# A change to a kernel

A Trainium2 kernel in raw Bass. Each change is traced through the code before it is run; then its result is given, and at the end why.

## The inputs

From the reference program:

~~~python
kernel_name = 'mk_dlrm_tower_d1_rec_r8_d3a3b1'
~~~

The reference program's inputs, by name, type and shape:

~~~text
r_dense_features: float32 [512, 128]
ids: int32 [512, 26]
tbl_0: float32 [12500, 128]
tbl_1: float32 [12500, 128]
tbl_2: float32 [125000, 128]
tbl_3: float32 [12500, 128]
tbl_4: float32 [1000, 128]
tbl_5: float32 [12500, 128]
tbl_6: float32 [1000, 128]
tbl_7: float32 [1250, 128]
tbl_8: float32 [1250, 128]
tbl_9: float32 [12500, 128]
tbl_10: float32 [1250, 128]
tbl_11: float32 [1000, 128]
tbl_12: float32 [12500, 128]
tbl_13: float32 [1000, 128]
tbl_14: float32 [1250, 128]
tbl_15: float32 [1250, 128]
tbl_16: float32 [12500, 128]
tbl_17: float32 [1000, 128]
tbl_18: float32 [12500, 128]
tbl_19: float32 [1250, 128]
tbl_20: float32 [1000, 128]
tbl_21: float32 [1250, 128]
tbl_22: float32 [1250, 128]
tbl_23: float32 [1250, 128]
tbl_24: float32 [1250, 128]
tbl_25: float32 [1000, 128]
W_top1: float32 [607, 512]
b_top1: float32 [512]
W_top2: float32 [512, 256]
b_top2: float32 [256]
W_top3: float32 [256, 1]
~~~

## The kernel

This version passes the check below. Lines that stand in the diff are not repeated here, as marked.

~~~python
import concourse.bass as bass
from concourse import mybir
from contextlib import ExitStack
N_TABLES = 26
NF = N_TABLES + 1
B, D = 512, 128
P = 128
TILES = B // P
H1, H2 = 512, 256
ROWS = [12500, 12500, 125000, 12500, 1000, 12500, 1000, 1250, 1250, 12500, 1250, 1000, 12500, 1000, 1250, 1250,
        12500, 1000, 12500, 1250, 1000, 1250, 1250, 1250, 1250, 1000]
SMALL = [4, 6, 11, 13, 17, 20, 25, 7, 8, 10, 14]
GATHERED = [t for t in range(N_TABLES) if t not in SMALL]
TP_ROWS = 125
SPREAD = TP_ROWS // 16 * 16
MAX_CHUNKS = max(ROWS[t] for t in SMALL) // TP_ROWS
ORDER = [0] + [t + 1 for t in GATHERED] + [t + 1 for t in SMALL]
POS_GATHERED, POS_SMALL = 1, 1 + len(GATHERED)
GROUPS = [(t, f, min(f + 4, len(GATHERED))) for t in range(TILES) for f in range(0, len(GATHERED), 4)]
GROUPS_BEFORE = [sum(g[0] < t for g in GROUPS) for t in range(TILES + 1)]
DIAGS = (NF - 1) // 2
PAIRS = DIAGS * NF
CHUNKS = 3
CHUNK = PAIRS // CHUNKS
SQ = 32
SPAN = NF + DIAGS
def pair_rows():
    rows = []
    for d in range(1, DIAGS + 1):
        for f in range(NF):
            i, j = sorted((ORDER[f], ORDER[(f + d) % NF]))
            rows.append(D + i * NF - i * (i + 1) // 2 + (j - i - 1))
    return rows
def dlrm_tower(nc, ids, ids_small, dense, tables, w_dense, w_pairs, b1, w2, b2, w3, ident_src, rownum_src, out):
    fp32, fp32r, i16, i32, u32 = (mybir.dt.float32, mybir.dt.float32r, mybir.dt.int16, mybir.dt.int32,
                                  mybir.dt.uint32)
# ... lines 37 to 48 stand in the diff
        def ps(name, shape):
            return ctx.enter_context(nc.psum_tensor(name, shape, fp32))
        def sem(name):
            return ctx.enter_context(nc.semaphore(name))
        idx = sb("idx", [P, TILES, N_TABLES], i32)
# ... lines 54 to 95 stand in the diff
        lo_done = sem("lo_done")
        hot_done = sem("hot_done")
        hot_used = sem("hot_used")
        distance_done = sem("distance_done")
        act_hot_done = sem("act_hot_done")
        act_hot_used = sem("act_hot_used")
        look_out = sem("look_out")
        turn_done = sem("turn_done")
# ... lines 104 to 110 stand in the diff
        gram_half = sem("gram_half")
        gram_out = sem("gram_out")
        picked = sem("picked")
        picked_act = sem("picked_act")
        chunk_out = sem("chunk_out")
        h1_act, h1_dve = sem("h1_act"), sem("h1_dve")
        h2_act, h2_dve = sem("h2_act"), sem("h2_dve")
        h1_done, h1_out = sem("h1_done"), sem("h1_out")
        h2_done, h2_out = sem("h2_done"), sem("h2_out")
        y_done, y_out = sem("y_done"), sem("y_out")
        stored = sem("stored")
# ... lines 122 to 129 stand in the diff
        def skewed_gram(first, end):
            whole = gram_t[:, :]
            return bass.AP(whole.tensor, whole.offset + SQ + (SQ + 1) * first,
# ... lines 133 to 142 stand in the diff
        group = sum(len(e) for e in EARLY)
        def rows_until(end):
            nonlocal group
            steps = [("rows", n) for n in range(group, end)]
            group = max(group, end)
            return steps
        def gram_pieces(t, first, end):
            return [("gram", (t, i)) for i in range(first, end)]
        def hidden1_pieces(t, first, end):
            return [("hidden1", (t, m)) for m in range(first, end)]
        STEPS = gram_pieces(0, 0, 3) + [("dense", 0)] + gram_pieces(0, 3, 6) + [("dense", 1)] + gram_pieces(0, 6, 8)
        STEPS += rows_until(GROUPS_BEFORE[2] + 1) + gram_pieces(1, 0, 3) + [("pairs", 0)]
        STEPS += rows_until(GROUPS_BEFORE[2] + 2) + hidden1_pieces(0, 0, 2) + gram_pieces(1, 3, 5)
        STEPS += hidden1_pieces(0, 2, 4) + gram_pieces(1, 5, 8) + [("hidden2", 0)]
        STEPS += rows_until(GROUPS_BEFORE[2] + 3) + [("pairs", 1), ("output", 0)] + rows_until(GROUPS_BEFORE[3])
        STEPS += hidden1_pieces(1, 0, 2) + gram_pieces(2, 0, 3) + hidden1_pieces(1, 2, 4) + gram_pieces(2, 3, 6)
        STEPS += [("hidden2", 1)] + gram_pieces(2, 6, 8) + [("dense", 2)] + rows_until(GROUPS_BEFORE[3] + 1)
        STEPS += [("output", 1), ("pairs", 2)] + rows_until(GROUPS_BEFORE[3] + 2)
        STEPS += hidden1_pieces(2, 0, 4) + rows_until(GROUPS_BEFORE[4] - 1)
# ... lines 162 to 168 stand in the diff
                   turn_ps[:, (JOB["pairs", last_t] + 1) % 2, 0:P]]
        block = ctx.enter_context(nc.Block())
# ... lines 171 to 209 stand in the diff
            sp.wait_ge(y_out, TILES)
            sp.dma_start(out.rearrange("b o -> o b"), y[:]).then_inc(stored, 16)
            sp.wait_ge(stored, 16)
        @block.gpsimd
        def _(pool):
            nc.gpsimd.memset(pairs[:], 1.0).then_inc(ones_done, 1)
            pool.wait_ge(idx_in, 16)
            for n, (t, f0, f1) in enumerate(GROUPS):
                for f in range(f0, f1):
                    tab = GATHERED[f]
                    nc.gpsimd.indirect_dma_start(
                        rows[:, t, f, :], None, tables[tab][:, :],
                        bass.IndirectOffsetOnAxis(ap=idx[:, t, tab:tab + 1].bitcast(u32), axis=0),
                    ).then_inc(rows_in[n], 16)
# ... lines 224 to 237 stand in the diff
                for f in range(f0, f1):
                    last = nc.tensor.transpose(turn_ps[:, job % 2, (f - f0) * P:(f - f0 + 1) * P],
                                               rows[:, t, f, :], ident[:])
                last.then_inc(turn_done, 1)
            def product(k, c, part, first, last):
                if c < chunks(k) - ACT_CHUNKS[k]:
                    n = HOTS_BEFORE[k] + c
                    pe.wait_ge(hot_done, n + 1)
                    one_hot, used = hot[:, n % HOTS, :], hot_used
                else:
# ... lines 248 to 269 stand in the diff
                            product(k, c, hi, c == 0, False)
                            product(k, c, lo, False, c == chunks(k) - 1)
# ... lines 272 to 280 stand in the diff
                    for j in range(P // SQ):
                        b = t * P + j * SQ + s
                        last = nc.tensor.matmul(gram_ps[t % 2][j * SQ:j * SQ + NF, s * SQ:s * SQ + NF],
                                                feat[:, b, :], feat[:, b, :], start=True, stop=True)
                if piece == GRAM_PIECES - 1:
                    last.then_inc(gram_done, 1)
            def turn_pairs(t):
                job = JOB["pairs", t]
                pe.wait_ge(picked, t + 1)
                if t == last_t:
                    pe.wait_ge(picked_act, 1)
                pe.wait_ge(turn_out, job - 1)
                for c in range(CHUNKS):
                    last = nc.tensor.transpose(turn_ps[0:CHUNK, job % 2, c * P:(c + 1) * P],
                                               pairs_s[:, t % 2, c * CHUNK:(c + 1) * CHUNK], ident[:])
                last.then_inc(turn_done, 1)
            def dense(t):
                if t == 0:
                    pe.wait_ge(weights_in, 16 * WEIGHT_LOADS)
                    pe.wait_ge(wsum_done, 1)
                    pe.wait_ge(dense_out, 1)
                if t >= 2:
                    pe.wait_ge(y_out, t - 1)
                for m in range(H1_PIECES):
                    nc.tensor.matmul(mlp_ps[:, t % 2, m * P:(m + 1) * P], wds[:, m * P:(m + 1) * P],
                                     dense_t[:, t * P:(t + 1) * P], start=(m == 0), stop=False,
                                     skip_group_check=True)
            def hidden1(t, m):
                if m == 0:
                    pe.wait_ge(turn_out, JOB["pairs", t] + 1)
                o = mlp_ps[:, t % 2, m * P:(m + 1) * P]
                cols = slice(m * P, (m + 1) * P)
                for c in range(CHUNKS):
                    k = CHUNK + 1 if c == 0 else CHUNK
                    last = nc.tensor.matmul(o, wp[0:k, c, cols], pairs[0:k, t % 2, c, :], start=False,
                                            stop=(c == CHUNKS - 1), skip_group_check=True)
                if m == H1_PIECES - 1:
                    last.then_inc(h1_done, 1)
            def hidden2(t):
                pe.wait_ge(h1_out, t + 1)
                for m in range(H2 // P):
                    for k in range(H1 // P):
                        w = w2_sb[:, k, :].rearrange("p (q m) -> p m q", m=H2 // P)[:, m, :]
                        last = nc.tensor.matmul(mlp_ps[:, t % 2, m * P:(m + 1) * P], w, h1[:, k * P:(k + 1) * P],
                                                start=(k == 0), stop=(k == H1 // P - 1))
                last.then_inc(h2_done, 1)
            def finish(t):
                for c in range(CHUNKS):
                    pe.wait_ge(chunk_out, c + 1)
                    for m in range(H1_PIECES):
                        k = CHUNK + 1 if c == 0 else CHUNK
                        last = nc.tensor.matmul(wide_ps[m], wp[0:k, c, m * P:(m + 1) * P], pairs[0:k, t % 2, c, :],
                                                start=False, stop=(c == CHUNKS - 1))
                        if c == CHUNKS - 1:
                            last.then_inc(h1_done, 1)
                for k in range(H1_PIECES):
                    if k % 2 == 0:
                        pe.wait_ge(h1_dve, k // 2 + 1)
                    else:
                        pe.wait_ge(h1_act, k // 2 + 1)
                    for m in range(H2 // P):
                        w = w2_sb[:, k, :].rearrange("p (q m) -> p m q", m=H2 // P)[:, m, :]
                        last = nc.tensor.matmul(gram_b[:, m * 4 * P:m * 4 * P + P], w, h1[:, k * P:(k + 1) * P],
                                                start=(k == 0), stop=(k == H1_PIECES - 1))
                        if k == H1_PIECES - 1:
                            last.then_inc(h2_done, 1)
                pe.wait_ge(y_out, t)
                for k in range(H2 // P):
                    if k == 0:
                        pe.wait_ge(h2_act, 1)
                    else:
                        pe.wait_ge(h2_dve, 1)
                    last = nc.tensor.matmul(mlp_ps[0:1, 0, 0:P], w3_sb[:, k:k + 1], h2[:, k * P:(k + 1) * P],
                                            start=(k == 0), stop=(k == H2 // P - 1))
                last.then_inc(y_done, 1)
            def finish_dense(t, first, end):
                if first == 0:
                    pe.wait_ge(y_out, t - 1)
                    pe.wait_ge(gram_out, t)
                else:
                    pe.wait_ge(turn_out, JOB["pairs", t])
                for m in range(first, end):
                    nc.tensor.matmul(wide_ps[m], wds[:, m * P:(m + 1) * P], dense_t[:, t * P:(t + 1) * P],
                                     start=True, stop=False)
            def output(t):
                pe.wait_ge(h2_out, t + 1)
                for k in range(H2 // P):
                    last = nc.tensor.matmul(mlp_ps[0:1, t % 2, 0:P], w3_sb[:, k:k + 1], h2[:, k * P:(k + 1) * P],
                                            start=(k == 0), stop=(k == H2 // P - 1))
                last.then_inc(y_done, 1)
            pe.wait_ge(warm_cleared, 1)
            for i in range(WARM_UPS):
# ... lines 373 to 379 stand in the diff
            for step, n in STEPS:
                if step == "rows":
                    transpose_group(n)
                elif step == "gram":
                    gram(*n)
                elif step == "hidden1":
                    hidden1(*n)
                elif step == "dense":
                    dense(n)
                elif step == "last_dense":
                    finish_dense(n, 0, H1_PIECES - 1)
                elif step == "pairs":
                    if n == last_t:
                        finish_dense(n, H1_PIECES - 1, H1_PIECES)
                    turn_pairs(n)
                elif step == "hidden2":
                    hidden2(n)
                elif step == "output":
                    output(n)
                elif step == "finish":
                    finish(n)
# ... lines 401 to 409 stand in the diff
                act.wait_ge(turn_done, job + 1)
# ... lines 411 to 429 stand in the diff
                    if n >= 1:
                        act.wait_ge(act_hot_done, n)
                    nc.scalar.activation(distance[:, :], ids_rep[0:TP_ROWS, k, :], ACT.Abs, scale=-1.0,
                                         bias=rownum[0:TP_ROWS, col:col + 1]).then_inc(distance_done, 1)
                    act.wait_ge(distance_done, n + 1)
                    if n >= ACT_HOTS:
# ... lines 436 to 445 stand in the diff
                if t == 0:
                    act.wait_ge(ones_done, 1)
                if t >= 2:
                    act.wait_ge(h1_done, t - 1)
                if t == last_t:
                    for c in range(CHUNKS):
                        nc.scalar.copy(pairs[0:CHUNK, t % 2, c, :],
                                       turn_ps[0:CHUNK, job % 2, c * P:(c + 1) * P]).then_inc(chunk_out, 1)
                    return
                nc.scalar.copy(pairs[0:CHUNK, t % 2, :, :],
                               turn_ps[0:CHUNK, job % 2, 0:CHUNKS * P].rearrange("p (c b) -> p c b", c=CHUNKS),
                               ).then_inc(turn_out, 1)
            def relu2(t):
                act.wait_ge(h2_done, t + 1)
                if t >= 1:
                    act.wait_ge(y_done, t)
                for m in range(H2 // P):
                    last = nc.scalar.activation(h2[:, m * P:(m + 1) * P], mlp_ps[:, t % 2, m * P:(m + 1) * P],
                                                ACT.Relu, bias=b2_sb[:, m:m + 1])
                last.then_inc(h2_out, 1)
            def pick_first(t):
                act.wait_ge(gram_half, t + 1)
                act.wait_ge(turn_done, JOB["pairs", t - 2] + 1)
                nc.scalar.copy(picked_pairs(t, 0, NF - DIAGS), skewed_gram(0, NF - DIAGS)).then_inc(picked_act, 1)
            def finish(t):
                act.wait_ge(h2_done, t)
                for m in (1, 3):
                    act.wait_ge(h1_done, t + m + 1)
                    nc.scalar.activation(h1[:, m * P:(m + 1) * P], wide_ps[m], ACT.Relu).then_inc(h1_act, 1)
                act.wait_ge(y_done, t)
                act.wait_ge(h2_done, t + 1)
                nc.scalar.activation(h2[:, 0:P], gram_b[:, 0:P], ACT.Relu, bias=b2_sb[:, 0:1]).then_inc(h2_act, 1)
                act.wait_ge(y_done, t + 1)
                nc.scalar.copy(y[0:1, t * P:(t + 1) * P], mlp_ps[0:1, 0, 0:P]).then_inc(y_out, 1)
# ... lines 480 to 495 stand in the diff
            act.wait_ge(weights_in, 16 * WEIGHT_LOADS)
            for step, n in STEPS:
                if step == "rows":
                    copy_group(n)
                elif step == "pick":
                    pick_first(n)
                elif step == "pairs":
                    copy_pairs(n)
                elif step == "hidden2":
                    relu2(n)
                elif step == "output":
                    copy_output(n)
                elif step == "finish":
# ... lines 509 to 516 stand in the diff
                                            ALU.subtract).then_inc(lo_done, 1)
# ... lines 518 to 524 stand in the diff
                        dve.wait_ge(hot_used, n - HOTS + 1)
                    col = row_column(k, c)
                    nc.vector.tensor_scalar(hot[:, n % HOTS, :], ids_rep[0:TP_ROWS, k, :],
                                            rownum[0:TP_ROWS, col:col + 1], None, ALU.is_equal).then_inc(hot_done, 1)
            def turn_gram(t):
                dve.wait_ge(gram_done, t + 1)
                if t >= 1:
                    dve.wait_ge(picked, t)
                src = gram_ps[t % 2][:, :].rearrange("p (s g) -> p g s", g=SQ)
                dst = gram_t[:, :].rearrange("p (g f) -> p g f", f=SQ)
                nc.vector.transpose(dst[:, 0:NF, :], src[:, 0:NF, :]).then_inc(gram_half, 1)
                nc.vector.transpose(dst[:, NF:SPAN, :], src[:, 0:DIAGS, :]).then_inc(gram_out, 1)
                dve.wait_ge(gram_out, t + 1)
                if t >= 2:
                    dve.wait_ge(turn_done, JOB["pairs", t - 2] + 1)
                first = NF - DIAGS if t == last_t else 0
                nc.vector.tensor_copy(picked_pairs(t, first, NF), skewed_gram(first, NF)).then_inc(picked, 1)
            def relu1(t):
                dve.wait_ge(h1_done, t + 1)
                if t >= 1:
                    dve.wait_ge(h2_done, t)
                nc.vector.tensor_scalar(h1[:], mlp_ps[:, t % 2, :], 0.0, None, ALU.max).then_inc(h1_out, 1)
            def finish(t):
                dve.wait_ge(h2_done, t)
                for m in (0, 2):
                    dve.wait_ge(h1_done, t + m + 1)
                    nc.vector.tensor_scalar(h1[:, m * P:(m + 1) * P], wide_ps[m], 0.0, None,
                                            ALU.max).then_inc(h1_dve, 1)
                dve.wait_ge(y_done, t)
                dve.wait_ge(h2_done, t + 2)
# ... lines 555 to 568 stand in the diff
            for step, n in STEPS:
                if step == "gram" and n[1] == GRAM_PIECES - 1:
                    turn_gram(n[0])
                elif step == "hidden1" and n[1] == H1_PIECES - 1:
                    relu1(n[0])
                elif step == "finish":
                    finish(n)
def kernel(**inputs):
    import numpy as np
    import concourse.bacc as bacc
    from concourse.bass_utils import run_bass_kernel_spmd
    nc = bacc.Bacc("TRN2", target_bir_lowering=False, num_devices=1)
    arrays = {}
    def give(name, a):
        name = "in_" + name
        a = np.ascontiguousarray(a)
        arrays[name] = a
        return nc.dram_tensor(name, a.shape, mybir.dt.from_np(a.dtype), kind="ExternalInput").ap()
    w1 = np.asarray(inputs["W_top1"])
    ids = np.asarray(inputs["ids"])
    n_pairs = CHUNKS * CHUNK
    rownum = np.concatenate([np.arange(P)[:, None] * c + np.arange(MAX_CHUNKS)[None, :] for c in (8, 10)], 1)
    args = [
        give("ids", ids.reshape(TILES, P, N_TABLES).transpose(1, 0, 2)),
        give("ids_small", np.ascontiguousarray(ids.T[SMALL]).view(np.int16)[:, ::2]),
        give("dense", inputs["r_dense_features"]),
        [give(f"tbl_{t}", inputs[f"tbl_{t}"]) for t in range(N_TABLES)],
        give("w_dense", np.concatenate([w1[0:D], w1[D + n_pairs:]], 0)),
        give("w_pairs", w1[pair_rows()]),
        give("b1", inputs["b_top1"]),
        give("w2", inputs["W_top2"]),
        give("b2", inputs["b_top2"]),
        give("w3", inputs["W_top3"]),
        give("ident", np.eye(P, dtype=np.float32)),
        give("rownum", rownum.astype(np.float32)),
    ]
    out = nc.dram_tensor("out_0", (B, 1), mybir.dt.float32, kind="ExternalOutput").ap()
    dlrm_tower(nc, *args, out)
    return run_bass_kernel_spmd(nc, [arrays], core_ids=[0]).results[0]["out_0"]
~~~

## The check

Each version is built for the chip and then run in the instruction-level simulator with its race detector on. The run must end, and the outputs must be finite and agree with the reference within bounds. A version can fail by a data race, a semaphore race, a deadlock, NaN or inf, wrong values, a read of memory that it has not written, or a refusal by the build. The simulator fills memory that was never written with NaN and refuses most reads of bytes that still belong to an earlier tile. The race detector takes semaphore waits and drains, with what follows from them, as order. Queue order serves between TensorE's matmuls and transposes, except in the row-tile case below; on another engine it does not order a compute instruction's write after an earlier compute instruction's read, whatever the distance. It also counts as data races, when nothing orders them, two engines on one PSUM bank and 32-partition quadrant, reads included; two matmuls from different row tiles of one tiling mode into one bank and quadrant; and two Pool instructions in which different Q7 cores both read or both write the same 16 partitions, the cores being counted from each operand's start partition. A wait on an engine's compute instruction covers its earlier compute instructions. Most reads of SBUF or PSUM bytes last written under another tensor's name are refused, padding included.

## Change 1, to the kernel above

~~~diff
--- before.py
+++ after.py
@@ -37,12 +37,11 @@
     ALU, ACT = mybir.AluOpType, mybir.ActivationFunctionType
     K = len(SMALL)
     NG = len(GATHERED)
-    RAWS, SPLITS, HOTS, ACT_HOTS = 3, 3, 9, 3
-    HALVED = 2
+    RAWS, SPLITS, HOTS, ACT_HOTS = 5, 3, 9, 3
+    FIRST_PARTS = [(0, 2), (2, 4), (4, 8)]
     WARM_UPS = 10
     WEIGHT_LOADS = 6
-    ID_LOADS = 3
-    IDS_OF = -(-K // ID_LOADS)
+    ID_LOADS = [(0, 1), (1, 2), (2, 4), (4, 7), (7, K)]
     with ExitStack() as ctx:
         def sb(name, shape, dt=fp32):
             return ctx.enter_context(nc.sbuf_tensor(name, shape, dt))
@@ -54,42 +53,45 @@
         ident = sb("ident", [P, P])
         rownum = sb("rownum", [P, 2 * MAX_CHUNKS])
         ids_rep = sb("ids_rep", [P, K, B], i16)
-        raw = sb("raw", [TP_ROWS, RAWS, MAX_CHUNKS * D])
+        raw = sb("raw", [P, RAWS, MAX_CHUNKS * D])
         hi = sb("hi", [TP_ROWS, SPLITS, MAX_CHUNKS * D], fp32r)
         lo = sb("lo", [TP_ROWS, SPLITS, MAX_CHUNKS * D], fp32r)
-        hot = sb("hot", [TP_ROWS, HOTS, B], fp32r)
+        hot = sb("hot", [P, HOTS, B], fp32r)
         act_hot = sb("act_hot", [TP_ROWS, ACT_HOTS, B], fp32r)
         distance = sb("distance", [TP_ROWS, B])
         rows = sb("rows", [P, TILES, NG, D])
         dense_sb = sb("dense_sb", [P, TILES, D])
         dense_t = sb("dense_t", [D, B])
         feat = sb("feat", [D, B, NF])
-        gram_t = sb("gram_t", [P, SPAN * SQ])
-        pairs_s = sb("pairs_s", [P, 2, PAIRS])
         pairs = sb("pairs", [P, 2, CHUNKS, P])
-        wd = sb("wd", [P, 2, H1])
         wds = sb("wds", [P, H1])
-        wp = sb("wp", [CHUNK + 1, CHUNKS, H1])
-        w2_sb = sb("w2_sb", [P, H1 // P, H2])
         b2_sb = sb("b2_sb", [P, H2 // P])
         w3_sb = sb("w3_sb", [P, H2 // P])
-        h1 = sb("h1", [P, H1 // P * P])
-        h2 = sb("h2", [P, H2 // P * P])
         y = sb("y", [1, B])
         warm = sb("warm", [P, 4 * P], mybir.dt.bfloat16)
+        late = hot[:, :, :].rearrange("p n b -> p (n b)").bitcast(fp32)
+        gram_t = late[:, 0:SPAN * SQ]
+        pairs_s = late[:, SPAN * SQ:SPAN * SQ + 2 * PAIRS].rearrange("p (a n) -> p a n", a=2)
+        h1 = late[:, 5 * B:5 * B + H1]
+        h2 = late[:, 6 * B:6 * B + H2]
+        SLOT = (K - RAWS) % RAWS
+        spent = raw[:, SLOT:SLOT + 2, :].rearrange("p s n -> p (s n)")
+        wp = spent[0:CHUNK + 1, 0:CHUNKS * H1].rearrange("p (c n) -> p c n", c=CHUNKS)
+        wd = spent[:, CHUNKS * H1:(CHUNKS + 2) * H1].rearrange("p (a n) -> p a n", a=2)
+        w2_sb = raw[:, (SLOT + 2) % RAWS, 0:H1 // P * H2].rearrange("p (k n) -> p k n", k=H1 // P)
         turn_ps = ps("turn_ps", [P, 2, 4 * P])
         gram_a = ps("gram_a", [P, SQ * SQ])
         gram_b = ps("gram_b", [P, SQ * SQ])
         mlp_ps = ps("mlp_ps", [P, 2, 4 * P])
-        look_ps = gram_b[:, :].rearrange("p (k b) -> p k b", k=2)
         gram_ps = [gram_a, gram_b]
         idx_in = sem("idx_in")
         const_in = sem("const_in")
         dense_in = sem("dense_in")
         weights_in = sem("weights_in")
         rownum_in = sem("rownum_in")
-        ids_in = [sem(f"ids_in{k}") for k in range(ID_LOADS)]
-        half_in = sem("half_in")
+        ids_in = [sem(f"ids_in{i}") for i in range(len(ID_LOADS))]
+        low_in = sem("low_in")
+        part_in = [sem(f"part_in{i}") for i in range(len(FIRST_PARTS) + 2)]
         table_in = [sem(f"table_in{k}") for k in range(K)]
         rows_in = [sem(f"rows_in{n}") for n in range(len(GROUPS))]
         hi_done = sem("hi_done")
@@ -104,7 +106,6 @@
         turn_out = sem("turn_out")
         dense_out = sem("dense_out")
         warm_cleared = sem("warm_cleared")
-        gram_cleared = sem("gram_cleared")
         ones_done = sem("ones_done")
         wsum_done = sem("wsum_done")
         gram_done = sem("gram_done")
@@ -122,8 +123,16 @@
         def chunks(k):
             return ROWS[SMALL[k]] // TP_ROWS
         def parts(k):
+            if k == 0:
+                return [(c0 * D, c1 * D) for c0, c1 in FIRST_PARTS]
             w = chunks(k) * D
-            return [(0, w // 2), (w // 2, w)] if k < HALVED else [(0, w)]
+            return [(0, w // 2), (w // 2, w)] if k == 1 else [(0, w)]
+        def loads_of(k):
+            return [i for i, (k0, k1) in enumerate(ID_LOADS) if k0 <= k < k1][0]
+        LAST_PAIR = (K - 1) // 2
+        def look_banks(pair):
+            return gram_ps[(LAST_PAIR - pair + 1) % 2]
+        LOOK_COPIES = LAST_PAIR + 2
         PARTS_BEFORE = [sum(len(parts(i)) for i in range(k)) for k in range(K + 1)]
         def row_column(k, c):
             return MAX_CHUNKS + c if chunks(k) == MAX_CHUNKS else c
@@ -133,10 +142,11 @@
                            [whole.ap[0], [SQ, DIAGS], [SQ + 1, end - first]])
         def picked_pairs(t, first, end):
             return pairs_s[:, t % 2, :].rearrange("p (d f) -> p d f", f=NF)[:, :, first:end]
-        ACT_CHUNKS = [2 if chunks(k) == MAX_CHUNKS else 1 for k in range(K)]
+        ACT_CHUNKS = [2 if chunks(k) == MAX_CHUNKS and k % 2 else 1 for k in range(K)]
         HOTS_BEFORE = [sum(chunks(i) - ACT_CHUNKS[i] for i in range(k)) for k in range(K + 1)]
         ACT_HOTS_BEFORE = [sum(ACT_CHUNKS[:k]) for k in range(K + 1)]
-        EARLY = [[], [0], [1], [], [2], [3], [4], [], [5], [6], [7]]
+        EARLY = [[], [0], [], [1], [2], [3], [4], [5], [], [6], [7]]
+        DENSE_AFTER = 2
         GRAM_PIECES = 8
         H1_PIECES = H1 // P
         last_t = TILES - 1
@@ -162,7 +172,9 @@
         STEPS += [("last_dense", last_t)] + rows_until(GROUPS_BEFORE[4])
         STEPS += gram_pieces(last_t, 0, 8)
         STEPS += [("pick", last_t), ("hidden2", 2), ("pairs", last_t), ("output", 2), ("finish", last_t)]
-        JOBS = [("dense", 0)] + [("rows", n) for e in EARLY for n in e]
+        JOBS = []
+        for k in range(K):
+            JOBS += [("turn_dense", 0)] * (k == DENSE_AFTER) + [("rows", n) for n in EARLY[k]]
         JOBS += [step for step in STEPS if step[0] in ("rows", "pairs")]
         JOB = {job: i for i, job in enumerate(JOBS)}
         wide_ps = [mlp_ps[:, 1, 0:P], gram_a[:, 0:P], gram_a[:, 4 * P:5 * P],
@@ -171,39 +183,48 @@
         @block.sync
         def _(sp):
             def load_ids(i):
-                k0, k1 = i * IDS_OF, min((i + 1) * IDS_OF, K)
+                k0, k1 = ID_LOADS[i]
                 row = ids_small[k0:k1, :].rearrange("(a k) b -> a (k b)", a=1)
                 sp.dma_start(ids_rep[:, k0:k1, :].rearrange("p k b -> p (k b)"),
                              row.to_broadcast([P, (k1 - k0) * B])).then_inc(ids_in[i], 16)
             def source(k):
                 return tables[SMALL[k]].rearrange("(p c) d -> p (c d)", c=chunks(k))
-            half, end = chunks(0) // 2 * D, chunks(0) * D
-            def load_first_half():
-                sp.dma_start(raw[0:SPREAD, 0, 0:half], source(0)[0:SPREAD, 0:half]).then_inc(half_in, 16)
-                sp.dma_start(raw[SPREAD:TP_ROWS, 0, 0:end], source(0)[SPREAD:TP_ROWS]).then_inc(half_in, 16)
-            def load_second_half():
-                sp.dma_start(raw[0:SPREAD, 0, half:end], source(0)[0:SPREAD, half:]).then_inc(table_in[0], 16)
+            def load_low(k):
+                end = chunks(k) * D
+                sp.dma_start(raw[SPREAD:TP_ROWS, k, 0:end], source(k)[SPREAD:TP_ROWS]).then_inc(low_in, 16)
+            def load_part(k, i):
+                w0, w1 = parts(k)[i]
+                sp.dma_start(raw[0:SPREAD, k, w0:w1],
+                             source(k)[0:SPREAD, w0:w1]).then_inc(part_in[PARTS_BEFORE[k] + i], 16)
             def load_table(k):
                 end = chunks(k) * D
                 sp.dma_start(raw[0:SPREAD, k % RAWS, 0:end], source(k)[0:SPREAD]).then_inc(table_in[k], 16)
                 sp.dma_start(raw[SPREAD:TP_ROWS, k % RAWS, 0:end], source(k)[SPREAD:TP_ROWS]).then_inc(table_in[k], 16)
             sp.dma_start(idx[:], ids).then_inc(idx_in, 16)
-            load_first_half()
-            load_ids(0)
-            sp.dma_start(rownum[:], rownum_src).then_inc(rownum_in, 16)
-            load_second_half()
-            load_table(1)
+            load_part(0, 0)
+            load_low(0)
+            load_part(0, 1)
+            load_part(0, 2)
+            load_ids(1)
+            load_part(1, 0)
+            load_low(1)
+            load_part(1, 1)
+            load_ids(2)
+            load_table(2)
             sp.dma_start(ident[:], ident_src).then_inc(const_in, 16)
-            load_ids(1)
-            load_table(2)
-            load_ids(2)
             sp.dma_start(dense_sb[:], dense.rearrange("(t p) d -> p t d", p=P)).then_inc(dense_in, 16)
+            load_table(3)
+            load_ids(3)
+            load_table(4)
+            load_ids(4)
             for k in range(RAWS, K):
                 sp.wait_ge(lo_done, PARTS_BEFORE[k - RAWS + 1])
                 load_table(k)
-            sp.dma_start(wd[:], w_dense.rearrange("(a p) n -> p a n", p=P)).then_inc(weights_in, 16)
+            sp.wait_ge(lo_done, PARTS_BEFORE[K - RAWS + 2])
             sp.dma_start(wp[0:CHUNK, :, :], w_pairs.rearrange("(c p) n -> p c n", p=CHUNK)).then_inc(weights_in, 16)
             sp.dma_start(wp[CHUNK:CHUNK + 1, 0, :], b1.rearrange("(a n) -> a n", a=1)).then_inc(weights_in, 16)
+            sp.dma_start(wd[:], w_dense.rearrange("(a p) n -> p a n", p=P)).then_inc(weights_in, 16)
+            sp.wait_ge(lo_done, PARTS_BEFORE[K - RAWS + 3])
             sp.dma_start(w2_sb[:], w2.rearrange("(k p) n -> p k n", p=P)).then_inc(weights_in, 16)
             sp.dma_start(b2_sb[:], b2.rearrange("(p k) -> p k", k=H2 // P)).then_inc(weights_in, 16)
             sp.dma_start(w3_sb[:], w3.rearrange("(p k) o -> p (k o)", k=H2 // P)).then_inc(weights_in, 16)
@@ -224,14 +245,19 @@
         @block.tensor
         def _(pe):
             def transpose_dense():
+                job = JOB["turn_dense", 0]
                 pe.wait_ge(const_in, 16)
                 pe.wait_ge(dense_in, 16)
+                if job >= 2:
+                    pe.wait_ge(turn_out, job - 1)
                 for t in range(TILES):
-                    last = nc.tensor.transpose(turn_ps[:, 0, t * P:(t + 1) * P], dense_sb[:, t, :], ident[:])
+                    last = nc.tensor.transpose(turn_ps[:, job % 2, t * P:(t + 1) * P], dense_sb[:, t, :], ident[:])
                 last.then_inc(turn_done, 1)
             def transpose_group(n):
                 job = JOB["rows", n]
                 t, f0, f1 = GROUPS[n]
+                if n == 0:
+                    pe.wait_ge(const_in, 16)
                 pe.wait_ge(rows_in[n], 16 * (f1 - f0))
                 if job >= 2:
                     pe.wait_ge(turn_out, job - 1)
@@ -248,22 +274,22 @@
                     n = ACT_HOTS_BEFORE[k] + c - (chunks(k) - ACT_CHUNKS[k])
                     pe.wait_ge(act_hot_done, n + 1)
                     one_hot, used = act_hot[:, n % ACT_HOTS, :], act_hot_used
-                done = nc.tensor.matmul(look_ps[:, k % 2, :], part[:, k % SPLITS, c * D:(c + 1) * D],
+                done = nc.tensor.matmul(look_banks(k // 2)[:, k % 2 * B:(k % 2 + 1) * B], part[:, k % SPLITS, c * D:(c + 1) * D],
                                         one_hot, start=first, stop=last)
                 if part is lo:
                     done.then_inc(used, 1)
             def look_up(k):
-                if k >= 2:
-                    pe.wait_ge(look_out, k - 1)
+                if k >= 4:
+                    pe.wait_ge(look_out, k // 2 - 1)
                 for i, (w0, w1) in enumerate(parts(k)):
                     cols = range(w0 // D, w1 // D)
-                    if (k, i) == (0, 0):
-                        pe.wait_ge(hi_done, 1)
+                    if k == 0:
+                        pe.wait_ge(hi_done, i + 1)
                         for c in cols:
                             product(k, c, hi, c == 0, False)
-                        pe.wait_ge(lo_done, 1)
+                        pe.wait_ge(lo_done, i + 1)
                         for c in cols:
-                            product(k, c, lo, False, False)
+                            product(k, c, lo, False, c == chunks(k) - 1)
                     else:
                         pe.wait_ge(lo_done, PARTS_BEFORE[k] + i + 1)
                         for c in cols:
@@ -272,9 +298,7 @@
             def gram(t, piece):
                 if piece == 0:
                     pe.wait_ge(turn_out, JOB["rows", GROUPS_BEFORE[t + 1] - 1] + 1)
-                    pe.wait_ge(look_out, K if t == 0 else K + 1)
-                    if t == 0:
-                        pe.wait_ge(gram_cleared, 1)
+                    pe.wait_ge(look_out, LOOK_COPIES - 1 if t == 0 else LOOK_COPIES)
                     if t >= 2:
                         pe.wait_ge(gram_out, t - 1)
                 for s in range(piece * SQ // GRAM_PIECES, (piece + 1) * SQ // GRAM_PIECES):
@@ -373,7 +397,7 @@
                 nc.tensor.matmul(turn_ps[:, 0, :], warm[:, 0:P], warm[:], start=True, stop=True)
             for k in range(K):
                 look_up(k)
-                if k == 1:
+                if k == DENSE_AFTER:
                     transpose_dense()
                 for n in EARLY[k]:
                     transpose_group(n)
@@ -401,9 +425,10 @@
         @block.scalar
         def _(act):
             def copy_dense():
-                act.wait_ge(turn_done, 1)
-                nc.scalar.copy(dense_t[:], turn_ps[:, 0, :]).then_inc(dense_out, 1)
-                nc.scalar.copy(feat[:, :, 0], turn_ps[:, 0, :]).then_inc(turn_out, 1)
+                job = JOB["turn_dense", 0]
+                act.wait_ge(turn_done, job + 1)
+                nc.scalar.copy(dense_t[:], turn_ps[:, job % 2, :]).then_inc(dense_out, 1)
+                nc.scalar.copy(feat[:, :, 0], turn_ps[:, job % 2, :]).then_inc(turn_out, 1)
             def copy_group(n):
                 job = JOB["rows", n]
                 t, f0, f1 = GROUPS[n]
@@ -411,19 +436,21 @@
                 nc.scalar.copy(feat[:, t * P:(t + 1) * P, POS_GATHERED + f0:POS_GATHERED + f1],
                                turn_ps[:, job % 2, 0:(f1 - f0) * P].rearrange("p (f b) -> p b f", f=f1 - f0),
                                ).then_inc(turn_out, 1)
-            def split_high(k):
+            def split_high(k, first, end):
                 if k >= SPLITS:
                     act.wait_ge(act_hot_used, ACT_HOTS_BEFORE[k - SPLITS + 1])
-                for i, (w0, w1) in enumerate(parts(k)):
-                    if (k, i) == (0, 0):
-                        act.wait_ge(half_in, 32)
+                for i in range(first, end):
+                    w0, w1 = parts(k)[i]
+                    if k <= 1:
+                        act.wait_ge(low_in, 16 * (k + 1))
+                        act.wait_ge(part_in[PARTS_BEFORE[k] + i], 16)
                     else:
-                        act.wait_ge(table_in[k], 16 if k == 0 else 32)
+                        act.wait_ge(table_in[k], 32)
                     nc.scalar.copy(hi[:, k % SPLITS, w0:w1], raw[:, k % RAWS, w0:w1]).then_inc(hi_done, 1)
             def act_one_hots(k):
                 if k == 0:
                     act.wait_ge(rownum_in, 16)
-                act.wait_ge(ids_in[k // IDS_OF], 16)
+                act.wait_ge(ids_in[loads_of(k)], 16)
                 for i in range(ACT_CHUNKS[k]):
                     n = ACT_HOTS_BEFORE[k] + i
                     col = row_column(k, chunks(k) - ACT_CHUNKS[k] + i)
@@ -436,10 +463,12 @@
                         act.wait_ge(act_hot_used, n - ACT_HOTS + 1)
                     nc.scalar.activation(act_hot[:, n % ACT_HOTS, :], distance[:, :], ACT.Relu, scale=-1.0,
                                          bias=1.0).then_inc(act_hot_done, 1)
-            def copy_lookups(k):
-                act.wait_ge(act_hot_used, ACT_HOTS_BEFORE[k + 1])
-                for b0, b1 in [(0, P), (P, B)] if k == K - 1 else [(0, B)]:
-                    nc.scalar.copy(feat[:, b0:b1, POS_SMALL + k], look_ps[:, k % 2, b0:b1]).then_inc(look_out, 1)
+            def copy_lookups(pair):
+                k0, k1 = 2 * pair, min(2 * pair + 2, K)
+                act.wait_ge(act_hot_used, ACT_HOTS_BEFORE[k1])
+                found = look_banks(pair)[:, 0:(k1 - k0) * B].rearrange("p (k b) -> p b k", k=k1 - k0)
+                for b0, b1 in [(0, P), (P, B)] if pair == LAST_PAIR else [(0, B)]:
+                    nc.scalar.copy(feat[:, b0:b1, POS_SMALL + k0:POS_SMALL + k1], found[:, b0:b1, :]).then_inc(look_out, 1)
             def copy_pairs(t):
                 job = JOB["pairs", t]
                 act.wait_ge(turn_done, job + 1)
@@ -480,16 +509,20 @@
             def copy_output(t):
                 act.wait_ge(y_done, t + 1)
                 nc.scalar.copy(y[0:1, t * P:(t + 1) * P], mlp_ps[0:1, t % 2, 0:P]).then_inc(y_out, 1)
-            split_high(0)
+            act.dma_start(ids_rep[:, 0, :], ids_small[0:1, :].to_broadcast([P, B])).then_inc(ids_in[0], 16)
+            act.dma_start(rownum[:], rownum_src).then_inc(rownum_in, 16)
+            split_high(0, 0, 2)
             act_one_hots(0)
-            split_high(1)
+            split_high(0, 2, 3)
+            split_high(1, 0, 2)
             for k in range(K):
                 if k + 1 < K:
                     act_one_hots(k + 1)
                 if k + 2 < K:
-                    split_high(k + 2)
-                copy_lookups(k)
-                if k == 1:
+                    split_high(k + 2, 0, 1)
+                if k % 2 or k == K - 1:
+                    copy_lookups(k // 2)
+                if k == DENSE_AFTER:
                     copy_dense()
                 for n in EARLY[k]:
                     copy_group(n)
@@ -509,8 +542,9 @@
                     finish(n)
         @block.vector
         def _(dve):
-            def split_low(k):
-                for i, (w0, w1) in enumerate(parts(k)):
+            def split_low(k, first, end):
+                for i in range(first, end):
+                    w0, w1 = parts(k)[i]
                     dve.wait_ge(hi_done, PARTS_BEFORE[k] + i + 1)
                     nc.vector.tensor_tensor(lo[:, k % SPLITS, w0:w1], raw[:, k % RAWS, w0:w1],
                                             hi[:, k % SPLITS, w0:w1].bitcast(fp32),
@@ -518,7 +552,7 @@
             def one_hots(k, c0, c1):
                 if k == 0:
                     dve.wait_ge(rownum_in, 16)
-                dve.wait_ge(ids_in[k // IDS_OF], 16)
+                dve.wait_ge(ids_in[loads_of(k)], 16)
                 for c in range(c0, c1):
                     n = HOTS_BEFORE[k] + c
                     if n >= HOTS:
@@ -555,14 +589,11 @@
                 nc.vector.tensor_scalar(h2[:, P:2 * P], gram_b[:, 4 * P:5 * P], b2_sb[:, 1:2], 0.0,
                                         ALU.add, ALU.max).then_inc(h2_dve, 1)
             nc.vector.memset(warm[:].bitcast(u32), 0).then_inc(warm_cleared, 1)
-            nc.vector.memset(gram_a[:], 0.0).then_inc(gram_cleared, 1)
-            one_hots(0, 0, chunks(0) // 2)
-            split_low(0)
-            one_hots(0, chunks(0) // 2, chunks(0) - ACT_CHUNKS[0])
-            split_low(1)
+            for i, (c0, c1) in enumerate(FIRST_PARTS):
+                one_hots(0, c0, min(c1, chunks(0) - ACT_CHUNKS[0]))
+                split_low(0, i, i + 1)
             for k in range(1, K):
-                if k + 1 < K:
-                    split_low(k + 1)
+                split_low(k, 0, len(parts(k)))
                 one_hots(k, 0, chunks(k) - ACT_CHUNKS[k])
             dve.wait_ge(weights_in, 16 * WEIGHT_LOADS)
             nc.vector.tensor_tensor(wds[:], wd[:, 0, :], wd[:, 1, :], ALU.add).then_inc(wsum_done, 1)
~~~

### Trace

1. Hunks in order.
- Constants: RAWS 3→5; FIRST_PARTS gives table 0 three parts; ID_LOADS becomes five ranges.
- Buffers: raw and hot get P partitions. gram_t, pairs_s, h1, h2 become views of hot; wp, wd, w2_sb become views of raw. look_ps goes.
- Semaphores: half_in is replaced by low_in and part_in[5]; gram_cleared goes.
- Helpers: parts, loads_of, look_banks (gram_a and gram_b by turns), LOOK_COPIES. ACT_CHUNKS, EARLY, DENSE_AFTER and JOBS are altered.
- SP: new load order, with weights behind lo_done waits.
- PE: dense transpose uses job % 2; look-ups go by pairs; gram waits on LOOK_COPIES.
- ACT: split_high by ranges, copy_lookups by pair, two own DMAs.
- DVE: split_low by ranges, gram_a memset dropped, split before one-hots from table 1 on.

2. Views of raw. K=11, so `SLOT = (K - RAWS) % RAWS` = 6%5 = 1. spent covers slots 1 and 2, 2560 columns. wp takes 1536 and wd 1024, exactly full. w2_sb takes 1024 of the 1280 columns of slot 3. Tables 6, 7 and 8 are the last in slots 1, 2 and 3. SP waits `PARTS_BEFORE[8]` before wp and `PARTS_BEFORE[9]` before w2. Each split_low follows hi_done, so ACT's reads are also behind these waits. There are six weight DMAs: wp, b1, wd, w2, b2, w3, which equals WEIGHT_LOADS. All clear.

3. Views of hot. It has 4608 columns. gram_t takes 0..1279, pairs_s 1280..1981, h1 2560..3071, h2 3072..3327, so none overlap. First write to gram_t: DVE after `gram_done`, and that increment follows every look-up in PE's queue. h1 and h2 writes follow h1_done and h2_done, later still. Both views keep the name hot. The skewed AP starts from `whole.offset`, which is 0, plus `SQ + (SQ + 1) * first`, with the 4608-column partition step taken from `whole.ap[0]`. The closing line is `dve.wait_ge(gram_done, t + 1)`.

4. Does dropping the gram_a memset leave unwritten PSUM? The transpose reads all 128 partitions, while gram matmuls write 27 of each 32. look_banks: pair 0→a, 1→b, 2→a, 3→b, 4→a, 5→b. Pair 4 (k=8,9) fills 1024 columns of gram_a on all 128 output partitions, and pair 3 fills gram_b. The padding is therefore finite, and skewed_gram reads position 32(f+d)+f with f<27, so it never picks padding.

5. Pair reuse. k=4 waits look_out≥1 (pair 0 copied, same banks); k=10 waits ≥4 (pair 3 copied). Copies: five for pairs 0..4, two for pair 5, total 7 = LOOK_COPIES. gram(0) waits 6: gram_a is free and feat columns 0..127 are complete. gram(1) waits 7, so gram_b is free. No bank conflict.

6. Turn jobs: rows0=0, turn_dense=1, rows1=2, rows2=3, rows3=4, rows4=5, rows5=6, rows6=7, rows7=8. PE and ACT emit them in this same order. Dense writes bank 1 while ACT may read bank 0. gram(0) waits turn_out≥5, which includes the dense copy into feat. Consistent.

7. Deadlock? DVE's hot n=9 (table 1) needs hot_used≥1, which comes from table 0 part 0; that needs only hi_done 1, lo_done 1 and two hots. A middle trip: ACT at k=6 makes act_one_hots(7), two of them, waiting until tables up to 5 are consumed. Those need look_out≥1, copied at k=1. The last: act_one_hots(10) at k=9 waits for table 8, whose look_out≥3 was reached at k=5. SP's prefix before the first lo_done wait, with ACT's two own DMAs, holds everything for tables 0..4. No cycle.

8. lo slots: split_low(k) follows hi_done of k, which follows act_hot_used up to table k-3, whose last lo product is on an ACT hot. Ordered.

9. DMA semaphores, one at a time. part_in has five, one DMA each. ids_in has one DMA each. table_in[k] for k≥2 gets two DMAs and is waited at 32, the full count. weights_in is waited at its full count. low_in differs: `load_low(0)` and `load_low(1)` both do `.then_inc(low_in, 16)`, and ACT does `act.wait_ge(low_in, 16 * (k + 1))`, so for k=0 the wait is for 16 out of a possible 32.
Is low(1) held back until low(0) has landed? SP's lines between are load_part(0,1), load_part(0,2), load_ids(1), load_part(1,0), none with a wait. Both can be in flight together. The Trainium skill's DMA page says that completion is not FIFO per issuing engine and that two DMAs in flight sharing one semaphore can meet a partial threshold with a mixture of increments.

10. Is it closed elsewhere? At the first copy `act.wait_ge(part_in[...], 16)` concerns partitions 0..111 through another DMA, issued before low(0), and gives nothing about low(0). Thus value 16 can come from low(1) or a mixture, and the copy to hi would read raw[112:125, 0] unordered with its load. The old code waited half_in at 32, its total. This suspicion stays open on the printed lines: the wait can be met by different increments. The second wait, 32, is sound.

11. New ACT DMAs: ids_rep[:,0,:] and rownum go out on ACT's queue with their own semaphores, and both ACT and DVE wait on ids_in[0] and rownum_in. Space: raw grows by 10240 bytes, while the removed tensors free more than that. Legal.

12. Weighing: the aliasing, PSUM turns and counts hold. The one fault found is low_in at 16 with two unordered DMAs behind it, met at ACT's first split_high. It is a semaphore race first, with a data race on raw as its consequence. The forecast is that the race detector reports the semaphore; the residual doubt is whether it treats same-queue DMAs as ordered.

Verdict before the run: it fails with a semaphore race (chance of passing: 14 in 100).

### Result

The version was refused by the build.

~~~text
AssertionError: matmul contraction dimension (K) mismatch: lhsT has 125, rhs has 128
  line 245, in dlrm_tower: @block.tensor
  line 399, in _: look_up(k)
  line 289, in look_up: product(k, c, hi, c == 0, False)
  line 277, in product: done = nc.tensor.matmul(look_banks(k // 2)[:, k % 2 * B:(k % 2 + 1) * B], part[:, k % SPLITS, c * D:(c + 1) * D],
~~~

## Trying a fix

The message stops at table 0's first hi product in `product`. Its `lhsT` is a slice of `hi`, which keeps `TP_ROWS` = 125 partitions; its `rhs` is `hot[:, n % HOTS, :]`, 128 since the change allocated `hot` with `P`. The allocation must stay, because `gram_t`, `pairs_s`, `h1` and `h2` need 128 partitions. Look-up accesses must therefore name `0:TP_ROWS`. The same slip stands in `one_hots` (128-row output, 125-row ids) and, through `raw`, in `split_high` and `split_low`. Slicing these four also keeps unwritten rows 125 to 127 unread. Step 10 rightly found a second fault, not this message: `low_in` at 16 can be met by increments of `load_low(1)`, unordered after the wait or the counted increments. Each load needs its own semaphore.

~~~diff
--- before.py
+++ after.py
@@ -91,5 +91,5 @@
         rownum_in = sem("rownum_in")
         ids_in = [sem(f"ids_in{i}") for i in range(len(ID_LOADS))]
-        low_in = sem("low_in")
+        low_in = [sem(f"low_in{k}") for k in range(2)]
         part_in = [sem(f"part_in{i}") for i in range(len(FIRST_PARTS) + 2)]
         table_in = [sem(f"table_in{k}") for k in range(K)]
@@ -192,5 +192,5 @@
             def load_low(k):
                 end = chunks(k) * D
-                sp.dma_start(raw[SPREAD:TP_ROWS, k, 0:end], source(k)[SPREAD:TP_ROWS]).then_inc(low_in, 16)
+                sp.dma_start(raw[SPREAD:TP_ROWS, k, 0:end], source(k)[SPREAD:TP_ROWS]).then_inc(low_in[k], 16)
             def load_part(k, i):
                 w0, w1 = parts(k)[i]
@@ -270,5 +270,5 @@
                     n = HOTS_BEFORE[k] + c
                     pe.wait_ge(hot_done, n + 1)
-                    one_hot, used = hot[:, n % HOTS, :], hot_used
+                    one_hot, used = hot[0:TP_ROWS, n % HOTS, :], hot_used
                 else:
                     n = ACT_HOTS_BEFORE[k] + c - (chunks(k) - ACT_CHUNKS[k])
@@ -443,9 +443,9 @@
                     w0, w1 = parts(k)[i]
                     if k <= 1:
-                        act.wait_ge(low_in, 16 * (k + 1))
+                        act.wait_ge(low_in[k], 16)
                         act.wait_ge(part_in[PARTS_BEFORE[k] + i], 16)
                     else:
                         act.wait_ge(table_in[k], 32)
-                    nc.scalar.copy(hi[:, k % SPLITS, w0:w1], raw[:, k % RAWS, w0:w1]).then_inc(hi_done, 1)
+                    nc.scalar.copy(hi[:, k % SPLITS, w0:w1], raw[0:TP_ROWS, k % RAWS, w0:w1]).then_inc(hi_done, 1)
             def act_one_hots(k):
                 if k == 0:
@@ -547,5 +547,5 @@
                     w0, w1 = parts(k)[i]
                     dve.wait_ge(hi_done, PARTS_BEFORE[k] + i + 1)
-                    nc.vector.tensor_tensor(lo[:, k % SPLITS, w0:w1], raw[:, k % RAWS, w0:w1],
+                    nc.vector.tensor_tensor(lo[:, k % SPLITS, w0:w1], raw[0:TP_ROWS, k % RAWS, w0:w1],
                                             hi[:, k % SPLITS, w0:w1].bitcast(fp32),
                                             ALU.subtract).then_inc(lo_done, 1)
@@ -559,5 +559,5 @@
                         dve.wait_ge(hot_used, n - HOTS + 1)
                     col = row_column(k, c)
-                    nc.vector.tensor_scalar(hot[:, n % HOTS, :], ids_rep[0:TP_ROWS, k, :],
+                    nc.vector.tensor_scalar(hot[0:TP_ROWS, n % HOTS, :], ids_rep[0:TP_ROWS, k, :],
                                             rownum[0:TP_ROWS, col:col + 1], None, ALU.is_equal).then_inc(hot_done, 1)
             def turn_gram(t):
~~~

All operands of the look-up then span 125 partitions, while the late views keep 128. Each `low_in` semaphore has one DMA and is waited at its full 16; one semaphore more is the only cost. The orders over reused slots of `raw`, `hot` and the PSUM banks stay as they were. The remaining risk is the fp32 views of the fp32r tensor `hot`, above all `skewed_gram`, which builds its pattern from `whole.tensor`. That leaves a pass more likely than not. Chance of passing: 77 in 100.

The patched version was refused by the build.

~~~text
DOES NOT COMPILE: [INTERNAL_ERROR] [NCC_INLA001] Unhandled exception with message: === BIR verification failed ===
Reason: Instruction output is consumed by FP32r matmult I-300 but is not rounded to FP32r
Instruction: I-1636
Opcode: Activation
Instruction Source: (Activation: I-1636)Source Kernel "kernel:"File "kernel.py",line 492
Output index: 0
Argument AP:
Access Pattern: [[4608,128],[1,128]]
Offset: 3072
Memory Location: {hot}@SB<0,85120>(128x18432)#Internal DebugInfo: <hot||[128, 9, 512]>
[cut]
~~~

### A second try, on top of the first

The width fault is gone and the patch let the build reach its verifier, which shows a second fault hidden behind it. Offset 3072 with 128 columns in `hot` is `h2[:, 0:P]`, since `6 * B` = 3072. An Activation writes it as plain fp32, yet a look-up matmul reads that part of `hot` as fp32r, and the verifier asks this write to be rounded. The read comes earlier, but the demand evidently follows the location. The DVE writes of `gram_t`, `pairs_s` and `h1` through `bitcast(fp32)` share the slip. Rounding them would lose precision. This repair takes fp32 bytes in a tensor that no fp32r matmul reads. `raw` has them: `gram_t` fills slot 4 (1280), `pairs_s` and `h1` take 702 + 512 of slot 0, and `h2` takes 256 beside `w2_sb`.

~~~diff
--- before.py
+++ after.py
@@ -70,10 +70,9 @@
         y = sb("y", [1, B])
         warm = sb("warm", [P, 4 * P], mybir.dt.bfloat16)
-        late = hot[:, :, :].rearrange("p n b -> p (n b)").bitcast(fp32)
-        gram_t = late[:, 0:SPAN * SQ]
-        pairs_s = late[:, SPAN * SQ:SPAN * SQ + 2 * PAIRS].rearrange("p (a n) -> p a n", a=2)
-        h1 = late[:, 5 * B:5 * B + H1]
-        h2 = late[:, 6 * B:6 * B + H2]
         SLOT = (K - RAWS) % RAWS
+        gram_t = raw[:, (SLOT + 3) % RAWS, 0:SPAN * SQ]
+        pairs_s = raw[:, (SLOT + 4) % RAWS, 0:2 * PAIRS].rearrange("p (a n) -> p a n", a=2)
+        h1 = raw[:, (SLOT + 4) % RAWS, 2 * PAIRS:2 * PAIRS + H1]
+        h2 = raw[:, (SLOT + 2) % RAWS, H1 // P * H2:H1 // P * H2 + H2]
         spent = raw[:, SLOT:SLOT + 2, :].rearrange("p s n -> p (s n)")
         wp = spent[0:CHUNK + 1, 0:CHUNKS * H1].rearrange("p (c n) -> p c n", c=CHUNKS)
~~~

Only look-up operands remain in `hot`, and every late write lands in fp32 `raw`, which no fp32r matmul reads. Tables 8, 9 and 10 are the last in slots 3, 4 and 0. PE waits for all of `lo_done` before `gram_done`, so the first late write follows every split. Weight loads touch other columns, and `skewed_gram` takes its offset and partition step from the view. What remains is a later fault that the build still hides. Chance of passing: 84 in 100.

The patched version passed the check.

The run confirms that the patched version builds and passes the check; it was not run on a chip. The patch cures both build faults and adds no wait. It gives up sharing `hot`, but the late tensors still reuse old space, now in `raw`. "The allocation must stay" held only while the views lay in `hot`; `TP_ROWS` would now do there. No run tested the `low_in` split alone, so that race rests on the code and not on a run.

## Why change 1 failed

Two build rules decide the case. A matmul's two operands must span the same contraction partitions; this comes from the first message, and it fits the Trainium skill's TensorE page, by which a matmul computes `lhsT.T @ rhs`. Before the change `hot` and `hi` were both allocated with `TP_ROWS`, so the full slices agreed.

The second rule comes from the second message: as it puts it for this Activation, an instruction output that an fp32r matmul consumes must be rounded to fp32r. The refused write goes through the view `h2` to the location `{hot}`, after the look-ups have read it, so the verifier went by place and not by time. `bitcast(fp32)` on the view changes the dtype of the write, and not the bytes that the look-ups read. Before the change `gram_t`, `pairs_s`, `h1` and `h2` had fp32 buffers of their own, and `hot` received only one-hots written as fp32r.

On a chip. The build refuses this version, so no program exists and nothing reaches a chip.

The trace in hindsight. No step compared operand shapes or dtypes across the new sharing. Step 1 recorded "raw and hot get P partitions", but steps 2 and 3 followed only the new late views, and step 11 closed the allocation with a space sum and "Legal". The build refused the version, so that "Legal" is false, and step 12 is false where it says that the aliasing holds. It was assumed that the old users of `hot` and `raw` still fitted their partners. Step 3 showed that the late views do not overlap and come after the look-ups, which holds, but it did not ask whether fp32 writes may share bytes with fp32r matmul operands.

The fault of steps 9 and 10 never reached the race detector, because the build stopped first. By the code it is real: the uncounted increments of `load_low(1)` are ordered neither after the wait nor after the increments that the wait counts, and the DMA page of the Trainium skill says that completion is not FIFO per issuing engine. In the patched version each of the two loads has its own semaphore. Step 12 ranked that fault first, although a build refusal precedes any simulated race.

To carry over. When a change alters a tensor's partition count, for instance so that other views can share it, go through every older `[:, ...]` use of that tensor and compare its partitions with the partner operand, matmul contraction first, before studying order. Then compare dtypes: a plain fp32 write such as this Activation's does not belong in a tensor that an fp32r matmul reads, even if it comes later.
